# A change to a kernel

A Trainium2 kernel in raw Bass. Each change is traced through the code before it is run; then its result is given, and at the end why.

## The inputs

The reference program's inputs, by name, type and shape:

~~~text
x: float32 [2500, 256]
src: int32 [40000]
dst: int32 [40000]
edge_weight: float32 [40000]
L0_gnn_W0: float32 [256, 256]
L0_gnn_al0: float32 [8, 32]
L0_gnn_ar0: float32 [8, 32]
L0_gnn_b0: float32 [256]
L0_gnn_W1: float32 [256, 256]
L0_gnn_al1: float32 [8, 32]
L0_gnn_ar1: float32 [8, 32]
L0_gnn_b1: float32 [256]
L2_gnn_wn0: float32 [256, 512]
L2_gnn_wr0: float32 [256, 512]
L2_gnn_b0: float32 [512]
L2_gnn_wn1: float32 [512, 256]
L2_gnn_wr1: float32 [512, 256]
L2_gnn_b1: float32 [256]
L2_gnn_wn2: float32 [256, 128]
L2_gnn_wr2: float32 [256, 128]
L2_gnn_b2: float32 [128]
L2_gnn_dw0: float32 [128, 256]
L2_gnn_db0: float32 [256]
L2_gnn_dw1: float32 [256, 512]
L2_gnn_db1: float32 [512]
L2_gnn_dw2: float32 [512, 256]
L2_gnn_db2: float32 [256]
L3_gnn_W: float32 [4, 256, 64]
L3_gnn_a: float32 [4, 1, 128]
~~~

## The kernel

This version passes the check below. Parts that the changes do not touch are left out, as marked.

~~~python
import concourse.bass as bass
from concourse import mybir
from contextlib import ExitStack
P = 128
N = 2500
E = 40000
D = 256
NT = (N + P - 1) // P
NP = NT * P
LAST = N - (NT - 1) * P
NCH = (E + P - 1) // P
NG = (NCH + P - 1) // P
CENTRE = NP // 2
FAR = 1.0e6
BIG = float(2 ** 60)
LO = 2048.0
# ... lines 17 to 21 left out
class Chain:
    def __init__(self, eng, sem):
        self.eng, self.sem, self.base, self.n = eng, sem, 0, 0
    def __call__(self, ins):
        ins.then_inc(self.sem, 1)
        self.n += 1
        return ins
    def wait(self):
        self.eng.wait_ge(self.sem, self.base + self.n)
# ... lines 31 to 36 left out
def build(nc, x, src, dst, ew, gat0, gat1, sage, dec, gat3, out):
    f32, f16, bf16, i32 = mybir.dt.float32, mybir.dt.float16, mybir.dt.bfloat16, mybir.dt.int32
    ALU, ACT, AX = mybir.AluOpType, mybir.ActivationFunctionType, mybir.AxisListType
    ds = bass.ds
    top = ExitStack()
    with top:
        def sb(name, shape, dt, ctx=top):
            return ctx.enter_context(nc.sbuf_tensor(name, shape, dt))
        names = [0]
        used = []
        class Phase(ExitStack):
            def sb(self, name, shape, dt):
                names[0] += 1
                return self.enter_context(nc.sbuf_tensor(f"{name}_{names[0]}", shape, dt))
            def ps(self, name, shape, dt=f32):
                names[0] += 1
                return self.enter_context(nc.psum_tensor(f"{name}_{names[0]}", shape, dt))
            def sem(self, name):
                names[0] += 1
                handle = nc.alloc_semaphore(f"{name}_{names[0]}")
                self.callback(lambda: used.append(handle))
                return handle
            def __exit__(self, *failure):
                done = super().__exit__(*failure)
                if used and failure[0] is None:
                    nc.clear_and_free_semaphores(list(used))
                    nc.all_engine_barrier()
                    used.clear()
                return done
        C = sb("C", [P, NT * NP], f16)
        HB = sb("HB", [P, NT * 264], f32)
        R = sb("R", [P, NT * 528], f32)
        Rh = R[:, :].bitcast(f16)
        ident = sb("ident", [P, P], f32)
        ident16 = sb("ident16", [P, P], f16)
        padneg = sb("padneg", [P, 1], f32)
        eps = sb("eps", [P, 1], f32)
        rdeg = sb("rdeg", [P, NT], f32)
        XB = R[:, 0:NT * D]
        AB = sb("AB", [P, NT * 16], f32)
        hmax = sb("hmax", [P, NT], f32)
# ... lines 78 to 84 stand in the diff
        widx = sb("widx", [P, NG * P], i32, late_)
        ewT = sb("ewT", [P, NG * P], f32, late_)
        srcT = sb("srcT", [P, NG * P], f32, edge)
        dstT = sb("dstT", [P, NG * P], f32, edge)
        keyT = sb("keyT", [P, NG * P], f32, edge)
        wcell = sb("wcell", [P, NG * P], f32, edge)
        late = sb("late", [P, NG * P], f32, edge)
        dum = top.enter_context(nc.semaphore("dum"))
        def hold(eng, sem, value):
            eng.wait_ge(sem, value)
            eng.sem_inc(dum, 1)
        def chunk(value, most):
            return nc.s_assert_within(value, 0, most, skip_runtime_bounds_check_because=
                                      "a range of chunks starts below NCH and is at most NCH or four chunks long")
        def rows_in(eng, dest, dram, sem):
            eng.dma_start(dest[:, 0:(NT - 1) * D].rearrange("p (t f) -> p t f", f=D),
                          dram[0:(NT - 1) * P, :].rearrange("(t p) f -> p t f", p=P)).then_inc(sem, 16)
            eng.dma_start(dest[0:LAST, (NT - 1) * D:NT * D], dram[(NT - 1) * P:N, :]).then_inc(sem, 16)
        with Phase() as ph:
            raw = [ph.sb(f"raw{i}", [P, NG * P], dt) for i, dt in enumerate((i32, i32, f32))]
# ... lines 105 to 118 left out
            pst = [ph.ps(f"pst{i}", [P, P]) for i in range(4)]
            s_xz, s_set, s_in, s_rf, s_t, s_ev, s_lohi, s_all, s_iota, s_z, s_st, s_v = (
                ph.sem(n) for n in ("xz", "set", "in", "rf", "t", "ev", "lohi", "all", "iota", "z", "st", "v"))
            block = ph.enter_context(nc.Block())
            @block.gpsimd
            def _(g):
# ... lines 125 to 128 left out
                g.memset(ident[:, :], 0.0).then_inc(s_z, 1)
# ... lines 130 to 142 left out
                g.tensor_copy(ident16[:, :], ident[:, :]).then_inc(s_z, 1)
# ... lines 144 to 148 left out
            def _(sp):
                sp.wait_ge(s_set, 4)
                full = NCH - 1 - (NG - 1) * P
                for q, a in enumerate((src, dst, ew)):
                    for g in range(NG - 1):
                        sp.dma_start(raw[q][:, g * P:(g + 1) * P],
                                     a[g * P * P:(g + 1) * P * P].rearrange("(c j) -> c j", j=P)).then_inc(s_in, 16)
                    sp.dma_start(raw[q][0:full, (NG - 1) * P:NG * P],
                                 a[(NG - 1) * P * P:(NCH - 1) * P].rearrange("(c j) -> c j", j=P)).then_inc(s_in, 16)
                    sp.dma_start(raw[q][full:full + 1, (NG - 1) * P:(NG - 1) * P + E - (NCH - 1) * P],
                                 a[(NCH - 1) * P:E].rearrange("(c j) -> c j", c=1)).then_inc(s_in, 16)
# ... lines 160 to 165 left out
            def _(pe):
                pe.wait_ge(s_z, 6)
                pe.wait_ge(s_rf, 1)
                for n in range(4 * NG):
# ... lines 170 to 173 left out
                    pe.transpose(pst[n % 4][:, :], a[:, g * P:(g + 1) * P], ident[:, :]).then_inc(s_t, 1)
            @block.vector
            def _(v):
                ch = Chain(v, s_v)
                v.wait_ge(s_in, 16 * 3 * (NG + 1))
# ... lines 179 to 181 left out
                v.scalar_tensor_tensor(key[:, :], rf[0][:, :], float(4096), rf[1][:, :], ALU.mult,
                                       ALU.add).then_inc(s_rf, 1)
# ... lines 184 to 207 left out
                for n in range(4 * NG):
                    q, g = divmod(n, NG)
                    v.wait_ge(s_t, n + 1)
                    if q < 2:
                        v.tensor_scalar((srcT, dstT)[q][:, g * P:(g + 1) * P], pst[n % 4][:, :], -float(CENTRE),
                                        None, ALU.add).then_inc(s_ev, 1)
# ... lines 214 to 271 left out
        with Phase() as ph:
# ... lines 273 to 280 left out
            s_c, s_oh, s_used, s_out, s_same, s_late, s_abs, s_kdone = (
                ph.sem(n) for n in ("c", "oh", "used", "out", "same", "late", "abs", "kd"))
            s_key = [ph.sem(f"key{w}") for w in range(2)]
            s_x = ph.sem("x")
            block = ph.enter_context(nc.Block())
            PERBANK = 4
            NB = NT // PERBANK
# ... lines 288 to 291 left out
            def _(g):
# ... lines 293 to 299 left out
                with g.Fori(0, NT * DR // 2) as j:
                    for w in range(2):
# ... lines 302 to 308 left out
                        g.tensor_tensor(same[:, w, :, :], same[:, w, :, :],
                                        notlater[:, :].unsqueeze(1).to_broadcast([P, 4, P]), ALU.add).then_inc(s_same, 1)
# ... lines 311 to 321 left out
            def _(a):
                a.sem_inc(s_late, 8)
                a.sem_inc(s_kdone, 2)
                with a.Fori(0, NT // 2) as half:
                    for side in range(2):
# ... lines 327 to 340 left out
                        for b in SHARED + OWN:
                            dest = C[:, :].rearrange("p (s d) -> p s d", d=NP)[:, b * PERBANK:(b + 1) * PERBANK, ds(t * P, P)]
                            a.activation(dest, bank(b, side).rearrange("p (s d) -> p s d", d=P), ACT.Copy).then_inc(s_out, 1)
# ... lines 344 to 359 left out
            def _(pe):
                pe.sem_inc(s_used, 4)
                pe.sem_inc(s_out, NB + 1)
                with pe.Fori(0, NT // 2) as half:
                    for side in range(2):
# ... lines 365 to 367 left out
                        def four(i, opening):
                            for u in range(4):
                                pe.wait_ge(s_oh, (before + i) * 8 + u * 2 + 2)
                                for s in range(NT):
                                    b, q = divmod(s, PERBANK)
                                    first_ = opening and u == 0 and q == 0
                                    if first_ and b in [OWN[0]] + SHARED:
                                        pe.wait_ge(s_out, t * NB + 1 + (b in SHARED and 1 + SHARED.index(b)))
# ... lines 376 to 381 left out
        with Phase() as ph:
            s_w = ph.sem("w")
            block = ph.enter_context(nc.Block())
            @block.vector
            def _(v):
                v.scalar_tensor_tensor(widx[:, :], late[:, :], float(OOB), wcell[:, :], ALU.mult, ALU.add).then_inc(s_w, 1)
# ... lines 388 to 396 left out
        def bc(ap, shape):
            return ap.to_broadcast(shape)
        def norm_memory(ph):
            return {**{n: ph.sb(n, [P, w * NT], f32) for n, w in (("st", 6), ("mv", 2), ("sd", 1), ("nmr", 1))},
                    **{n: ph.sem(n) for n in ("s_add", "s_bn", "s_mv", "s_sd", "s_rs")}}
        def norm_vector(v, m, residual=None):
            for t in range(NT):
                tile = XB[:, t * D:(t + 1) * D]
                if residual is not None:
                    v.tensor_tensor(tile, tile, residual[:, t * D:(t + 1) * D], ALU.add).then_inc(m["s_add"], 1)
                    if t:
                        v.wait_ge(m["s_add"], t)
                        v.bn_stats(m["st"][:, (t - 1) * 6:t * 6], XB[:, (t - 1) * D:t * D]).then_inc(m["s_bn"], 1)
                else:
                    v.bn_stats(m["st"][:, t * 6:t * 6 + 6], tile).then_inc(m["s_bn"], 1)
            if residual is not None:
                v.wait_ge(m["s_add"], NT)
                v.bn_stats(m["st"][:, (NT - 1) * 6:NT * 6], tile).then_inc(m["s_bn"], 1)
            v.wait_ge(m["s_bn"], NT)
            for t in range(NT):
                last = v.bn_aggr(m["mv"][:, 2 * t:2 * t + 2], m["st"][:, 6 * t:6 * t + 6])
            last.then_inc(m["s_mv"], 1)
            v.wait_ge(m["s_sd"], 1)
            v.reciprocal(m["sd"][:, :], m["sd"][:, :]).then_inc(m["s_rs"], 1)
            v.wait_ge(m["s_rs"], 1)
            mean = m["mv"][:, :].rearrange("p (t c) -> p t c", c=2)[:, :, 0]
            v.scalar_tensor_tensor(m["nmr"][:, :], mean, -1.0, m["sd"][:, :], ALU.mult, ALU.mult).then_inc(m["s_rs"], 1)
        def norm_scalar(a, m):
            a.wait_ge(m["s_mv"], 1)
            var = m["mv"][:, :].rearrange("p (t c) -> p t c", c=2)[:, :, 1]
            a.activation(m["sd"][:, :], var, ACT.Sqrt, bias=eps[:, 0:1]).then_inc(m["s_sd"], 1)
            a.wait_ge(m["s_rs"], 2)
        def attention(gat, nh, dh, split, norm, sgn, AB, scatter):
            K = D // P
            W2 = D + 2 * nh
            ABv = AB[:, 0:NT * 2 * nh].rearrange("p (t c) -> p t c", c=2 * nh)
            with Phase() as ph:
                Wx = ph.sb("Wx", [P, K, W2], f32)
                av = ph.sb("av", [P, 2, D], f32)
# ... lines 436 to 448 stand in the diff
                    if split:
                        for h in range(nh):
                            sp.dma_start(Wx[:, :, h * dh:(h + 1) * dh],
                                         gat[0][h].rearrange("(k p) f -> p k f", p=P)).then_inc(s_w, 16)
                            for j in range(2):
                                sp.dma_start(av[:, 1 - j, h * dh:(h + 1) * dh],
                                             gat[1][h, :, j * dh:(j + 1) * dh].to_broadcast([P, dh])).then_inc(s_w, 16)
                    else:
                        sp.dma_start(Wx[:, :, 0:D], gat[0].rearrange("(k p) f -> p k f", p=P)).then_inc(s_w, 16)
# ... lines 458 to 469 stand in the diff
                            ch(v.tensor_tensor(prod[:, 2 * k + j, :], Wx[:, k, 0:D], av[:, j, :], ALU.mult))
                    ch.wait()
                    for k in range(K):
                        for j in range(2):
                            last = v.tensor_reduce(Wx[:, k, D + j * nh:D + (j + 1) * nh],
# ... lines 475 to 483 stand in the diff
                        hold(v, s_M, t + 1)
                        v.tensor_copy(xT[:, u, :], psT[u][:, :]).then_inc(s_xT, 1)
                    def result(t, u):
                        hold(v, s_M, t + 3)
                        v.tensor_copy(AB[:, ds(t * 2 * nh, 2 * nh)], psH[u][:, D:W2]).then_inc(s_out, 1)
# ... lines 489 to 499 stand in the diff
                        norm_scalar(a, m_)
                    with a.Fori(0, NT // 2) as i:
                        for u in range(2):
                            t = i * 2 + u
                            hold(a, s_T, t + 1)
                            if norm:
                                a.activation(xn[:, u, :], XB[:, ds(t * D, D)], ACT.Relu, bias=m_["nmr"][:, ds(t, 1)],
                                             scale=m_["sd"][:, ds(t, 1)]).then_inc(s_xn, 1)
                            else:
                                a.activation(xn[:, u, :], HB[:, ds(t * D, D)], ACT.Copy).then_inc(s_xn, 1)
                @block.tensor
                def _(pe):
                    pe.sem_inc(s_T, 2)
                    pe.sem_inc(s_M, 2)
                    pe.wait_ge(s_wx, 1)
                    def turn(t, u):
                        hold(pe, s_xn, t + 1)
                        hold(pe, s_xT, t + 1)
                        for k in range(K):
                            m = pe.transpose(psT[u][:, k * P:(k + 1) * P], xn[:, u, k * P:(k + 1) * P], ident[:, :])
# ... lines 520 to 536 stand in the diff
            VP = HB[:, :].bitcast(f16)[:, 0:NT * S2].rearrange("p (t l c) -> p t l c", l=2, c=S2 // 2)
            TH = NT * nh
            heads = Phase()
            with heads as hp:
                cB = hp.sb("cB", [P, TH], f32)
                cN = None if split else hp.sb("cN", [P, TH], f32)
                F1, F2 = hp.sb("F1", [P, TH], f32), hp.sb("F2", [P, TH], f32)
                TURNED = [t for t in range(NT) if not split or t % 5 in (1, 3)]
                VS = hp.sb("VS", [P, len(TURNED), 2, S2 // 2], f16) if split else None
                with Phase() as ph:
                    U, V = ph.sb("U", [P, TH], f32), ph.sb("V", [P, TH], f32)
                    XC, tt = ph.sb("XC", [P, TH], f32), ph.sb("tt", [P, TH], f32)
                    tt2 = ph.sb("tt2", [P, TH], f32)
                    top1, most = ph.sb("top1", [P, nh + 1], f32), ph.sb("most", [P, nh + 1], f32)
                    kap = ph.sb("kap", [P, 1], f32)
                    F = ph.sb("F", [P, 2, S2], f32)
                    s_vp, s_v, s_top, s_all, s_e, s_ex, s_fac, s_F, s_FV, s_hi, s_lo = (
                        ph.sem(n) for n in ("vp", "v", "top", "all", "e", "ex", "fac", "F", "FV", "hi", "lo"))
                    block = ph.enter_context(nc.Block())
                    th = lambda q: q[:, :].rearrange("p (t h) -> p t h", h=nh)
                    cv, rv = ABv[:, :, 0:nh], ABv[:, :, nh:2 * nh]
                    def side(eng, t, u, w, q, s_done):
                        Fv = F[:, u, :].rearrange("p (h w c) -> p h w c", w=2, c=cw)
                        Ht = HB[:, ds(t * D, D)].rearrange("p (h d) -> p h d", d=dh)
                        qt = q[:, ds(t * nh, nh)].unsqueeze(2)
                        hold(eng, s_lo, t + 1)
                        eng.tensor_tensor(Fv[:, :, w, 0:dh], Ht, qt.to_broadcast([P, nh, dh]), ALU.mult).then_inc(s_done, 1)
                        eng.tensor_copy(Fv[:, :, w, dh:cw], qt).then_inc(s_done, 1)
# ... lines 565 to 573 left out
                    def _(v):
                        ch = Chain(v, s_v)
                        ch(v.tensor_scalar(th(XC), cv, float(sgn), None, ALU.mult))
                        ch(v.tensor_scalar(th(cB), cv, BIG, None, ALU.mult))
                        if not split:
                            ch(v.tensor_scalar(th(cN), cv, -BIG, None, ALU.mult))
                        ch(v.tensor_reduce(top1[:, nh:nh + 1], hmax[:, :], AX.X, ALU.max))
                        ch.wait()
                        ch(v.tensor_scalar(XC[:, TH - nh:TH], XC[:, TH - nh:TH], padneg[:, 0:1], None, ALU.add))
                        ch.wait()
                        ch(v.tensor_reduce(top1[:, 0:nh], XC[:, :].rearrange("p (t h) -> p h t", h=nh), AX.X, ALU.max))
# ... lines 585 to 587 left out
                        A = most[:, 0:nh].unsqueeze(1).to_broadcast([P, NT, nh])
# ... lines 589 to 605 left out
                        v.tensor_scalar(kap[:, :], kap[:, :], TOP * LO, None, ALU.mult).then_inc(s_e, 1)
# ... lines 607 to 616 left out
                        def low(t, u):
                            hold(v, s_hi, t + 1)
                            v.scalar_tensor_tensor(UV[:, ds(t, 1), 1, :], UV[:, ds(t, 1), 0, :], -LO,
                                                   F[:, u, :].unsqueeze(1), ALU.mult, ALU.add).then_inc(s_lo, 1)
# ... lines 621 to 625 left out
                    def _(a):
                        a.wait_ge(s_e, 1)
# ... lines 628 to 636 left out
                        def plain(t, u):
                            if not split:
                                hold(a, s_lo, t + 3)
                                uv = Rh[:, ds(t * 2 * S2, 2 * S2)].rearrange("p (l h w c) -> p l h w c", l=2, w=2, c=cw)
                                vp = HB[:, :].bitcast(f16)[:, ds(t * S2, S2)].rearrange("p (l h c) -> p l h c", l=2, c=cw)
# ... lines 642 to 646 left out
                        if split:
                            a.wait_ge(s_lo, NT + 2)
                            uv = UV.rearrange("p t l (h w c) -> p t l h w c", w=2, c=cw)
                            for n, t in enumerate(TURNED):
                                a.activation(VS[:, n].rearrange("p l (h c) -> p l h c", c=cw), uv[:, t, :, :, 1], ACT.Copy,
                                             scale=-1.0).then_inc(s_vp, 1)
                PARTS = 4 if split else 2
                TP = NT // PARTS
                W = TP * P
                RG = 10
                NB = (RG + 2) // 3
                SG = 4
# ... lines 659 to 661 left out
                assert RG == TP * (2 if split else 1)
                with Phase() as ph:
                    rows = ph.sb("rows", [P, 2, W], f32)
                    Rm = ph.sb("Rm", [P, SG, W], bf16)
                    M = ph.sb("M", [P, SG, W], f16)
                    Mn = ph.sb("Mn", [P, SG, W], f16) if split else None
                    tl = ph.sb("tl", [P, RG, cw if split else 2 * cw], f32)
                    stash = None if split else ph.sb("stash", [P, TP, dh], f32)
                    q1 = ph.sb("q1", [P, TP, cw], f32)
                    rec = ph.sb("rec", [P, TP], f32)
                    if scatter:
                        wi, wv = ([ph.sb(f"{n}{w}", [P, 1], dt) for w in range(2)] for n, dt in (("wi", i32), ("wv", f32)))
                    XW = cw if split else 2 * cw
                    ps = [[ph.ps(f"ps{b}{j}", [P, 3 * 2 * XW]) for j in range(NB)] for b in range(2)]
                    s_row = [ph.sem(f"row{b}") for b in range(2)]
                    s_R, s_M, s_Mn, s_cut, s_P, s_E, s_tl, s_v, s_wc, s_wd = (
                        ph.sem(n) for n in ("R", "M", "Mn", "cut", "P", "E", "tl", "v", "wc", "wd"))
                    block = ph.enter_context(nc.Block())
                    def region(b, r, l0=0, l1=2):
                        return ps[b][r // 3][:, (r % 3) * 2 * XW + l0 * XW:(r % 3) * 2 * XW + l1 * XW]
                    def banks(b, l):
                        for j in range(NB):
                            n = min(3, RG - 3 * j)
                            yield 3 * j, n, ps[b][j][:, 0:n * 2 * XW].rearrange("p (r l c) -> p r l c", l=2, c=XW)[:, :, l, :]
                    ONE = TURNED
                    TWO = [s for s in range(NT) if s not in ONE]
                    def cut(eng, q, s, wait):
                        if s < 0:
# ... lines 690 to 695 stand in the diff
                            for p in range(PARTS):
# ... lines 697 to 703 stand in the diff
                    def parts_in_order(eng, steps, rest):
                        def body(h, opening):
                            for p in range(PARTS):
                                landed(eng, h, p)
                                steps(h, p, 0, SG)
                                before = (h, p - 1) if p else None if opening else (h - 1, PARTS - 1)
                                rest(h, p, before)
                        body(0, True)
                        return body
                    @block.scalar
                    def _(a):
                        def steps(h, p, s0, s1):
                            for s in range(s0, s1):
                                if s in on_act[p]:
                                    cut(a, h * PARTS + p, s - SG, hold)
                                    a.activation(Rm[:, s % SG, :], rows[:, p % 2, :], ACT.Relu,
                                                 bias=cB[:, ds(h + s * nh, 1)]).then_inc(s_R, 1)
                        def evacuate(h, p):
# ... lines 722 to 724 left out
                            for r, n, part in banks(p % 2, 1):
                                ins = a.activation(tl[:, r:r + n, :], part, ACT.Copy, scale=1 / LO)
                            ins.then_inc(s_tl, 1)
# ... lines 728 to 732 left out
                        with a.Fori(1, nh) as h:
                            body(h, False)
                        evacuate(nh - 1, PARTS - 1)
                    @block.vector
                    def _(v):
                        v.sem_inc(s_M, 2 * len(ONE))
# ... lines 739 to 741 left out
                        ch = Chain(v, s_v)
                        def low_part(h, p, s):
                            u = s % SG
                            v.wait_ge(s_cut, (h * PARTS + p) * len(TWO) + TWO.index(s) + 1)
                            Cs = C[:, s * NP + p * W:s * NP + (p + 1) * W]
                            v.tensor_tensor(Mn[:, u, :], Cs, M[:, u, :], ALU.subtract).then_inc(s_Mn, 1)
                        def steps(h, p, s0, s1, between=()):
                            between = list(between)
                            for s in range(s0, s1):
                                g, u = (h * PARTS + p) * NT + s, s % SG
                                Cs = C[:, s * NP + p * W:s * NP + (p + 1) * W]
                                if s in on_act[p]:
                                    v.wait_ge(s_R, compared(h, p, s) + 1)
                                    v.wait_ge(s_P, g + 1)
                                    v.tensor_tensor(M[:, u, :], Rm[:, u, :], Cs, ALU.min).then_inc(s_M if s in ONE else s_cut, 1)
                                else:
                                    v.wait_ge(s_P, g + 1)
                                    v.scalar_tensor_tensor(M[:, u, :], rows[:, p % 2, :], cN[:, ds(h + s * nh, 1)], Cs,
                                                           ALU.is_gt, ALU.mult).then_inc(s_M, 1)
# ... lines 761 to 767 left out
                        def evacuation(h, p):
# ... lines 769 to 772 left out
                            room = HB[:, 0:NT * nh * cw] if split else R[:, :]
                            room = room.rearrange("p (t c) -> p t c", t=NT)
                            held = not split and p == 0
                            o = stash[:, :, :] if held else room[:, p * TP:(p + 1) * TP, ds(h * cw, dh)]
                            def add():
# ... lines 778 to 784 left out
                            def both():
                                ch.wait()
                                v.tensor_tensor(q1[:, :, :], q1[:, :, :], xv, ALU.add).then_inc(s_E, 1)
# ... lines 788 to 814 left out
                    def _(pe):
                        pe.sem_inc(s_P, SG)
                        with pe.Fori(0, nh) as h:
                            for p in range(PARTS):
                                q = h * PARTS + p
                                hold(pe, s_E, q + 1)
                                for s in range(NT):
                                    cut(pe, q, s, lambda eng, sem, value: eng.wait_ge(sem, value))
                                    for r in range(RG):
# ... lines 824 to 829 left out
                                        if split and side and s in TURNED:
                                            m = pe.matmul(region(p % 2, r), C[:, s * NP + p * W + (r % TP) * P:][:, 0:P],
                                                          VS[:, TURNED.index(s), :, ds(h * cw, cw)], start=False, stop=True,
                                                          skip_group_check=True)
                                        if not split:
                                            both = region(p % 2, r).rearrange("p (l c) -> p l c", l=2)
                                            m = pe.matmul(both[:, :, cw:2 * cw], C[:, s * NP + p * W + r * P:][:, 0:P],
                                                          VP[:, s, :, ds(h * cw, cw)], start=False, stop=True,
# ... lines 838 to 859 left out
        def elu(source, dest, bias_dram, nh, twice, around=None, residual=None):
            cw = D // nh + 1
            TB = 4
            BW = TB * D
            NBAT = NT // TB
            with Phase() as ph:
                bias = ph.sb("bias", [P, D], f32)
                e = ph.sb("e", [P, 2, BW], f32)
                s_b, s_v, s_in, s_e, s_ee, s_o = (ph.sem(n) for n in ("b", "v", "in", "e", "ee", "o"))
                block = ph.enter_context(nc.Block())
                rounds = 2 if twice else 1
                y = lambda i: dest[:, i * BW:(i + 1) * BW]
                order = [(i, w) for j in range(0, NBAT + 1, 2) for w in range(rounds) for i in range(j, min(j + 2, NBAT))]
                @block.sync
                def _(sp):
                    if bias_dram is not None:
                        sp.dma_start(bias[:, :], bias_dram.rearrange("(a f) -> a f", a=1).to_broadcast([P, D])).then_inc(s_b, 16)
                if around:
                    around(ph, block, s_in, lambda i: (s_o, order.index((i, rounds - 1)) + 1))
                @block.vector
# ... lines 880 to 902 stand in the diff
                        v.wait_ge(s_e, n + 1)
                        more = residual is not None and w == rounds - 1
                        if more:
# ... lines 906 to 911 stand in the diff
                        v.wait_ge(s_v, n + 1)
                        if more:
                            v.scalar_tensor_tensor(y(i), e[:, n % 2, :], -1.0, y(i), ALU.add, ALU.add).then_inc(s_o, 1)
                        else:
                            v.tensor_tensor(y(i), y(i), e[:, n % 2, :], ALU.add).then_inc(s_o, 1)
                    for n in range(len(order) + 1):
                        late_take = n < len(order) and n and order[n][0] == order[n - 1][0]
                        if n < len(order) and not late_take:
                            take(n)
                        if n:
                            finish(n - 1)
                        if late_take:
                            take(n)
                @block.scalar
                def _(a):
                    for n in range(len(order)):
                        a.wait_ge(s_e, n + 1)
                        a.activation(e[:, n % 2, :], e[:, n % 2, :], ACT.Exp).then_inc(s_ee, 1)
        def load_residual(ph, block, read, done):
            s_z, s_in = ph.sem("z"), ph.sem("rows")
            @block.gpsimd
            def _(g):
# ... lines 934 to 936 left out
                rows_in(g, XB, x, s_in)
                g.wait_ge(s_in, 32)
        attention(gat0[0:3], 8, 32, False, True, 1, AB, True)
        elu(R[:, :], HB, gat0[3], 8, False)
        attention(gat1[0:3], 8, 32, False, False, 1, AB, False)
        elu(R[:, :], HB, gat1[3], 8, False, load_residual)
        late_.close()
        K = D // P
        with Phase() as ph:
            Wl = ph.sb("Wl", [P, K, D], f32)
            xn, xT = ph.sb("xn", [P, 2, D], f32), ph.sb("xT", [P, 2, D], f32)
            m_ = norm_memory(ph)
            psT = [ph.ps(f"psT{u}", [P, D]) for u in range(2)]
            psH = [ph.ps(f"psH{u}", [P, D]) for u in range(2)]
            s_w, s_xn, s_T, s_xT, s_M, s_out = (ph.sem(n) for n in ("w", "xn", "T", "xT", "M", "out"))
            block = ph.enter_context(nc.Block())
            @block.sync
            def _(sp):
                sp.dma_start(Wl[:, :, :], wd.rearrange("(k p c) a -> p k (c a)", p=P, c=D)).then_inc(s_w, 16)
            @block.vector
            def _(v):
                norm_vector(v, m_, residual=HB)
                v.sem_inc(s_out, 2)
                v.sem_inc(s_xT, 2)
                def turned(t, u):
                    hold(v, s_T, t + 3)
                    hold(v, s_M, t + 1)
                    v.tensor_copy(xT[:, u, :], psT[u][:, :]).then_inc(s_xT, 1)
                def result(t, u):
                    hold(v, s_M, t + 3)
                    v.tensor_tensor(XB[:, ds(t * D, D)], XB[:, ds(t * D, D)], psH[u][:, :], ALU.add).then_inc(s_out, 1)
# ... lines 968 to 972 left out
            def _(a):
                norm_scalar(a, m_)
                with a.Fori(0, NT // 2) as i:
                    for u in range(2):
                        t = i * 2 + u
                        hold(a, s_T, t + 1)
                        a.activation(xn[:, u, :], XB[:, ds(t * D, D)], ACT.Relu, bias=m_["nmr"][:, ds(t, 1)],
                                     scale=m_["sd"][:, ds(t, 1)]).then_inc(s_xn, 1)
            @block.tensor
            def _(pe):
                pe.sem_inc(s_T, 2)
                pe.sem_inc(s_M, 2)
                pe.wait_ge(s_w, 16)
                def turn(t, u):
# ... lines 987 to 990 left out
                    m.then_inc(s_T, 1)
                def product(t, u):
# ... lines 993 to 996 left out
                    m.then_inc(s_M, 1)
# ... lines 998 to 1009 left out
        def parts(w, source, scaled):
            SPv = SP[:, 0:NT * 2 * w].rearrange("p (t l c) -> p t l c", l=2, c=w)
            with Phase() as ph:
                PU = 4
                L = ph.sb("L", [P, PU, w], f32)
                lsc = ph.sb("lsc", [P, 1], f32)
                mx, mxa = ph.sb("mx", [P, 1], f32), ph.sb("mxa", [P, 1], f32)
                s_v, s_m, s_a, s_s, s_h, s_L, s_lo = (ph.sem(n) for n in ("v", "m", "a", "s", "h", "L", "lo"))
# ... lines 1018 to 1024 left out
                def _(v):
                    ch = Chain(v, s_v)
                    if scaled:
                        v.tensor_reduce(mx[:, :], source[:, 0:NT * w], AX.X, ALU.max, apply_absolute_value=True).then_inc(s_m, 1)
# ... lines 1029 to 1042 left out
                    with v.Fori(0, NT // PU) as i:
                        for u in range(PU):
                            t = i * PU + u
                            hold(v, s_lo, i * PU + 1)
                            v.tensor_scalar(L[:, u, :], source[:, ds(t * w, w)], lsc[:, 0:1], None, ALU.mult).then_inc(s_L, 1)
                        hold(v, s_L, i * PU + PU)
                        for u in range(PU):
                            t = i * PU + u
                            hold(v, s_h, t + 1)
                            v.scalar_tensor_tensor(SPv[:, ds(t, 1), 1, :], SPv[:, ds(t, 1), 0, :], -LO,
                                                   L[:, u, :].unsqueeze(1), ALU.mult, ALU.add).then_inc(s_lo, 1)
# ... lines 1054 to 1069 left out
        with Phase() as ph:
            m_ = norm_memory(ph)
            s_x, s_n = ph.sem("x"), ph.sem("n")
# ... lines 1073 to 1081 left out
            def _(a):
                norm_scalar(a, m_)
                for t in range(NT):
                    a.activation(HB[:, t * D:(t + 1) * D], XB[:, t * D:(t + 1) * D], ACT.Relu, bias=m_["nmr"][:, t:t + 1],
                                 scale=m_["sd"][:, t:t + 1]).then_inc(s_n, 1)
# ... lines 1087 to 1089 left out
        with Phase() as ph:
# ... lines 1091 to 1097 left out
            xT = ph.sb("xT", [P, 2, 4 * P], f32)
# ... lines 1099 to 1104 left out
            s_c, s_w, s_A, s_tl, s_own, s_mean, s_T, s_xT, s_1, s_hT, s_O, s_out, s_v = (
                ph.sem(n) for n in ("c", "w", "A", "tl", "own", "mean", "T", "xT", "1", "hT", "O", "out", "v"))
# ... lines 1107 to 1111 left out
            def _(sp):
                for j, w in enumerate((wn0, wr0)):
                    sp.dma_start(W0[:, j * K:(j + 1) * K, :], w.rearrange("(k p) f -> p k f", p=P)).then_inc(s_w, 16)
                for j, w in enumerate((wn1, wr1)):
                    sp.dma_start(W1[:, :, j * H1:(j + 1) * H1], w.rearrange("(k p) f -> p k f", p=P)).then_inc(s_w, 16)
                with nc.allow_non_contiguous_dma("a bias of 512 elements, one to a partition"):
                    sp.dma_start(b0c[:, :], b0.rearrange("(f p) -> p f", p=P)).then_inc(s_w, 16)
                sp.dma_start(b1r[:, :], b1.rearrange("(a f) -> a f", a=1).to_broadcast([P, H1])).then_inc(s_w, 16)
            @block.tensor
            def _(pe):
                pe.sem_inc(s_xT, 2)
# ... lines 1123 to 1130 left out
                def turn(t, u):
# ... lines 1132 to 1136 left out
                    m.then_inc(s_T, 1)
# ... lines 1138 to 1151 left out
                def first(t, u):
                    total(t, u)
                    pe.wait_ge(s_w, 16 * 6)
# ... lines 1155 to 1167 left out
            def _(a):
                a.sem_inc(s_T, 2)
# ... lines 1170 to 1177 left out
                def copies(t, u):
                    hold(a, s_T, t + 3)
                    a.activation(xT[:, u, :], psT[:, :], ACT.Copy).then_inc(s_xT, 1)
                    hold(a, s_1, t + 1)
                    hold(a, s_O, t + 1)
                    for f in range(F0):
                        ins = a.activation(hT[:, u, f * P:(f + 1) * P], ps1[:, f * P:(f + 1) * P], ACT.Relu, bias=b0c[:, f:f + 1])
                    ins.then_inc(s_hT, 1)
                def first(t, u):
                    own(t, u)
                    low(t, u)
                    a.wait_ge(s_w, 16 * 6)
# ... lines 1190 to 1195 left out
            def _(v):
                v.sem_inc(s_mean, 2)
                v.sem_inc(s_out, 2)
                def mean(t, u):
                    hold(v, s_tl, t + 1)
                    hold(v, s_xT, t + 1)
                    v.tensor_scalar(rdeg[:, ds(t, 1)], psD[u][:, :], 1.0, None, ALU.max).then_inc(s_v, 1)
                    v.tensor_tensor(xs[:, u, 0:D], psA[u][:, 0:D], tl[:, u, :], ALU.add).then_inc(s_v, 1)
                    hold(v, s_v, t * 4 + 2)
                    v.reciprocal(rdeg[:, ds(t, 1)], rdeg[:, ds(t, 1)]).then_inc(s_v, 1)
                    hold(v, s_v, t * 4 + 3)
                    v.tensor_scalar(xs[:, u, 0:D], xs[:, u, 0:D], rdeg[:, ds(t, 1)], 16 / TOP, ALU.mult, ALU.mult).then_inc(s_mean, 1)
                    v.sem_inc(s_v, 1)
                def results(t, u):
                    hold(v, s_O, t + 3)
                    v.tensor_copy(XB[:, ds(t * H1, H1)], psO[:, 0:H1]).then_inc(s_out, 1)
                    v.tensor_tensor(HB[:, ds(t * H1, H1)], psO[:, H1:2 * H1], b1r[:, :], ALU.add).then_inc(s_out, 1)
                def first(t, u):
                    mean(t, u)
                    v.wait_ge(s_w, 16 * 6)
# ... lines 1216 to 1221 left out
        with Phase() as ph:
            W2 = ph.sb("W2", [P, K, 2 * H2], f32)
# ... lines 1224 to 1226 left out
            xT = ph.sb("xT", [P, 2, D], f32)
# ... lines 1228 to 1230 left out
            s_w, s_A, s_tl, s_x, s_T, s_xT, s_O, s_out, s_v = (
                ph.sem(n) for n in ("w", "A", "tl", "x", "T", "xT", "O", "out", "v"))
            block = ph.enter_context(nc.Block())
            @block.sync
            def _(sp):
                for j, w in enumerate((wn2, wr2)):
                    sp.dma_start(W2[:, :, j * H2:(j + 1) * H2], w.rearrange("(k p) f -> p k f", p=P)).then_inc(s_w, 16)
                sp.dma_start(b2r[:, :], b2.rearrange("(a f) -> a f", a=1).to_broadcast([P, H2])).then_inc(s_w, 16)
            @block.tensor
            def _(pe):
                pe.sem_inc(s_xT, 2)
# ... lines 1242 to 1247 left out
                def turn(t, u):
# ... lines 1249 to 1252 left out
                    m.then_inc(s_T, 1)
# ... lines 1254 to 1259 left out
                def first(t, u):
                    total(t, u)
                    pe.wait_ge(s_w, 16 * 3)
# ... lines 1263 to 1272 left out
            def _(a):
# ... lines 1274 to 1278 left out
                def copy(t, u):
                    hold(a, s_T, t + 1)
                    hold(a, s_O, t + 1)
                    a.activation(xT[:, u, :], psT[u][:, :], ACT.Copy).then_inc(s_xT, 1)
# ... lines 1283 to 1287 left out
            def _(v):
                v.sem_inc(s_x, 2)
                v.sem_inc(s_out, 4)
                def layer(t, u):
                    hold(v, s_tl, t + 1)
                    hold(v, s_xT, t + 1)
                    v.tensor_tensor(xs[:, u, :], psA[u][:, 0:D], tl[:, u, :], ALU.add).then_inc(s_v, 1)
                    hold(v, s_v, t * 2 + 1)
                    v.scalar_tensor_tensor(xs[:, u, :], xs[:, u, :], rdk[:, ds(t, 1)], HB[:, ds(t * D, D)],
                                           ALU.mult, ALU.add).then_inc(s_v, 1)
                    hold(v, s_v, t * 2 + 2)
                    v.tensor_scalar(xs[:, u, :], xs[:, u, :], 0.0, None, ALU.max).then_inc(s_x, 1)
                def results(t, u):
                    hold(v, s_O, t + 3)
                    v.tensor_copy(XB[:, ds(t * H2, H2)], psO[u][:, 0:H2]).then_inc(s_out, 1)
                    v.tensor_tensor(HB[:, ds(t * D, H2)], psO[u][:, H2:2 * H2], b2r[:, :], ALU.add).then_inc(s_out, 1)
                def first(t, u):
                    layer(t, u)
                    v.wait_ge(s_w, 16 * 3)
# ... lines 1307 to 1312 left out
        with Phase() as ph:
# ... lines 1314 to 1320 left out
            xT = ph.sb("xT", [P, 2, H2], f32)
# ... lines 1322 to 1330 left out
            s_w, s_A, s_tl, s_x, s_T, s_xT, s_0, s_h0, s_1, s_h1, s_O, s_out, s_v, s_y = (
                ph.sem(n) for n in ("w", "A", "tl", "x", "T", "xT", "0", "h0", "1", "h1", "O", "out", "v", "y"))
            s_xr = [ph.sem(f"xr{u}") for u in range(2)]
            block = ph.enter_context(nc.Block())
            @block.sync
            def _(sp):
                sp.dma_start(E0[:, :], dw0).then_inc(s_w, 16)
                for w, m in ((E1, dw1), (E2, dw2)):
                    sp.dma_start(w[:, :, :], m.rearrange("(k p) f -> p k f", p=P)).then_inc(s_w, 16)
                with nc.allow_non_contiguous_dma("biases of 768 elements, one to a partition"):
                    for w, m in ((c0, db0), (c1, db1)):
                        sp.dma_start(w[:, :], m.rearrange("(f p) -> p f", p=P)).then_inc(s_w, 16)
                sp.dma_start(c2[:, :], db2.rearrange("(a f) -> a f", a=1).to_broadcast([P, D])).then_inc(s_w, 16)
                with sp.Fori(0, NT // 2) as i:
                    for u in range(2):
                        t = i * 2 + u
                        sp.wait_ge(s_out, t + 1)
# ... lines 1348 to 1358 left out
            def _(pe):
                pe.sem_inc(s_xT, 1)
# ... lines 1361 to 1368 left out
                def turn(t, u):
                    hold(pe, s_x, t + 3)
                    hold(pe, s_xT, t + 1)
                    pe.transpose(psT[:, :], xs[:, u, :], ident[:, :]).then_inc(s_T, 1)
# ... lines 1373 to 1392 left out
                def step(t, i, u, sums=True, layers=True, last=True):
# ... lines 1394 to 1405 left out
                    if not layers and sums:
                        pe.wait_ge(s_w, 16 * 6)
                three_deep(pe, step)
            @block.scalar
            def _(a):
# ... lines 1411 to 1417 left out
                def copy(t, u):
                    hold(a, s_T, t + 1)
                    hold(a, s_0, t + 1)
                    a.activation(xT[:, u, :], psT[:, :], ACT.Copy).then_inc(s_xT, 1)
                def relu0(t, u):
                    hold(a, s_0, t + 3)
                    hold(a, s_1, t + 1)
                    for f in range(G0 // P):
                        ins = a.activation(h0[:, u, f * P:(f + 1) * P], ps0[:, f * P:(f + 1) * P], ACT.Relu, bias=c0[:, f:f + 1])
                    ins.then_inc(s_h0, 1)
                def relu1(t, u):
                    hold(a, s_1, t + 3)
                    hold(a, s_O, t + 1)
                    for f in range(G1 // P):
                        ins = a.activation(h1[:, u, f * P:(f + 1) * P], ps1[u][:, f * P:(f + 1) * P], ACT.Relu, bias=c1[:, f:f + 1])
# ... lines 1433 to 1516 left out
        with Phase() as last:
            xr = last.sb("xr", [P, NT * D], f32)
            s_xr, s_res = last.sem("xr"), last.sem("res")
            def write_result(ph, block, read, done):
                @block.gpsimd
                def _(g):
                    g.dma_start(xr[:, :], xd[:, :]).then_inc(s_xr, 16)
                    TB = 4
# ... lines 1525 to 1550 left out
~~~

## The check

Each version is built for the chip and then run in the instruction-level simulator with its race detector on. The run must end, and the outputs must be finite and agree with the reference within bounds. A version can fail by a data race, a semaphore race, a deadlock, NaN or inf, wrong values, a read of memory that it has not written, or a refusal by the build. The simulator fills memory that was never written with NaN and refuses most reads of bytes that still belong to an earlier tile.

## Change 1, to the kernel above

~~~diff
--- before.py
+++ after.py
@@ -78,7 +78,7 @@
         table = sb("table", [1, 4 * NT], i32)
         wd = nc.dram_tensor("wd", [D * D, 1], f32, kind="Internal").ap()
         xd = nc.dram_tensor("xd", [P, NT * D], f32, kind="Internal").ap()
-        rowd = nc.dram_tensor("rowd", [8, NP], f32, kind="Internal").ap()
+        rowd = nc.dram_tensor("rowd", [NT * 16, P], f32, kind="Internal").ap()
         keyd = nc.dram_tensor("keyd", [NG * P, P], f32, kind="Internal").ap()
         late_ = ExitStack()
         edge = ExitStack()
@@ -436,13 +436,14 @@
                 prod = ph.sb("prod", [P, 2 * K, D], f32)
                 xn = ph.sb("xn", [P, 2, D], f32)
                 xT = ph.sb("xT", [P, 2, D], f32)
-                rT = ph.sb("rT", [nh, NP], f32)
+                blocks = [(b, min(P, NT * 2 * nh - b)) for b in range(0, NT * 2 * nh, P)]
+                rT = ph.sb("rT", [P, len(blocks) * P], f32)
                 m_ = norm_memory(ph) if norm else None
                 psT = [ph.ps(f"psT{u}", [P, D]) for u in range(2)]
                 psH = [ph.ps(f"psH{u}", [P, W2]) for u in range(2)]
-                psR = [ph.ps(f"psR{u}", [nh, P]) for u in range(2)]
-                s_w, s_wx, s_xn, s_T, s_xT, s_M, s_out, s_v, s_rd = (
-                    ph.sem(n) for n in ("w", "wx", "xn", "T", "xT", "M", "out", "v", "rd"))
+                psR = ph.ps("psR", [P, len(blocks) * P])
+                s_tR, s_rT, s_w, s_wx, s_xn, s_T, s_xT, s_M, s_out, s_v, s_rd = (
+                    ph.sem(n) for n in ("tR", "rT", "w", "wx", "xn", "T", "xT", "M", "out", "v", "rd"))
                 block = ph.enter_context(nc.Block())
                 @block.sync
                 def _(sp):
@@ -458,12 +459,15 @@
                         for j in range(2):
                             sp.dma_start(av[:, j, :], gat[1 + j].rearrange("(a h) d -> a (h d)", a=1)
                                          .to_broadcast([P, D])).then_inc(s_w, 16)
-                    sp.wait_ge(s_out, 4 * NT + 8)
-                    sp.dma_start(rowd[0:nh, :], rT[:, :]).then_inc(s_rd, 16)
-                    sp.wait_ge(s_rd, 16)
+                    sp.wait_ge(s_rT, len(blocks))
+                    for n, (b, w) in enumerate(blocks):
+                        sp.dma_start(rowd[b:b + w, :], rT[0:w, n * P:(n + 1) * P]).then_inc(s_rd, 16)
+                    sp.wait_ge(s_rd, 16 * len(blocks))
                 @block.vector
                 def _(v):
                     ch = Chain(v, s_v)
+                    if norm:
+                        norm_vector(v, m_)
                     v.wait_ge(s_w, 16 * (3 * nh if split else 3))
                     for k in range(K):
                         for j in range(2):
@@ -475,9 +479,7 @@
                                                    prod[:, 2 * k + j, :].rearrange("p (h d) -> p h d", d=dh), AX.X,
                                                    ALU.add)
                     last.then_inc(s_wx, 1)
-                    if norm:
-                        norm_vector(v, m_)
-                    v.sem_inc(s_out, 8)
+                    v.sem_inc(s_out, 6)
                     v.sem_inc(s_xT, 2)
                     def turned(t, u):
                         hold(v, s_T, t + 3)
@@ -489,11 +491,14 @@
                         v.tensor_copy(HB[:, ds(t * D, D)], psH[u][:, 0:D]).then_inc(s_out, 1)
                         v.tensor_reduce(hmax[:, ds(t, 1)], psH[u][:, 0:D], AX.X, ALU.max,
                                         apply_absolute_value=True).then_inc(s_out, 1)
-                        v.tensor_scalar(rT[:, ds(t * P, P)], psR[u][:, :], BIG, None, ALU.mult).then_inc(s_out, 1)
                     def step(t, before, u):
                         turned(t, u)
                         result(before, 1 - u)
                     skewed(v, turned, step, result)
+                    for n, (b, w) in enumerate(blocks):
+                        v.wait_ge(s_tR, len(blocks))
+                        v.tensor_scalar(rT[0:w, n * P:(n + 1) * P], psR[0:w, n * P:(n + 1) * P], BIG, None, ALU.mult
+                                        ).then_inc(s_rT, 1)
                 @block.scalar
                 def _(a):
                     if norm:
@@ -520,17 +525,17 @@
                         m.then_inc(s_T, 1)
                     def product(t, u):
                         hold(pe, s_xT, t + 3)
-                        hold(pe, s_out, t * 4 + 4)
+                        hold(pe, s_out, t * 3 + 3)
                         for k in range(K):
-                            pe.matmul(psH[u][:, :], xT[:, u, k * P:(k + 1) * P], Wx[:, k, :], start=k == 0, stop=k == K - 1)
-                        for k in range(K):
-                            m = pe.matmul(psR[u][:, :], Wx[:, k, D + nh:W2], xT[:, u, k * P:(k + 1) * P],
-                                          start=k == 0, stop=k == K - 1)
+                            m = pe.matmul(psH[u][:, :], xT[:, u, k * P:(k + 1) * P], Wx[:, k, :], start=k == 0, stop=k == K - 1)
                         m.then_inc(s_M, 1)
                     def step(t, before, u):
                         turn(t, u)
                         product(before, 1 - u)
                     skewed(pe, turn, step, product)
+                    pe.wait_ge(s_out, 3 * NT + 6)
+                    for n, (b, w) in enumerate(blocks):
+                        pe.transpose(psR[0:w, n * P:(n + 1) * P], AB[:, b:b + w], ident[:, :]).then_inc(s_tR, 1)
             cw = dh + 1
             S2 = nh * 2 * cw
             UV = Rh[:, 0:NT * 2 * S2].rearrange("p (t l c) -> p t l c", l=2, c=S2)
@@ -690,6 +695,7 @@
                             q, s = q - 1, s + NT
                         steps, sem = (ONE, s_M) if s in ONE else (TWO, s_Mn)
                         wait(eng, sem, (q + 2) * len(steps) + steps.index(s) + 1)
+                    row_terms = rowd[0:NT * 2 * nh, :].rearrange("(t c) j -> c t j", c=2 * nh)
                     @block.sync
                     def _(sp):
                         with sp.Fori(0, nh) as h:
@@ -697,7 +703,8 @@
                                 if TWO:
                                     hold(sp, s_Mn, (h * PARTS + p + 1) * len(TWO))
                                 sp.wait_ge(s_M, (h * PARTS + p + 1) * len(ONE))
-                                sp.dma_start(rows[:, p % 2, :], rowd[ds(h, 1), p * W:(p + 1) * W].to_broadcast([P, W])
+                                sp.dma_start(rows[:, p % 2, :].rearrange("p (t j) -> p t j", j=P),
+                                             row_terms[ds(h + nh, 1), p * TP:(p + 1) * TP, :].to_broadcast([P, TP, P])
                                              ).then_inc(s_row[p % 2], 16)
                     def landed(eng, h, p):
                         hold(eng, s_row[p % 2], (h * (PARTS // 2) + p // 2 + 1) * 16)
@@ -880,23 +887,26 @@
                 def _(v):
                     if bias_dram is not None:
                         v.wait_ge(s_b, 16)
+                    def heads_of(i):
+                        room = source.rearrange("p (t c) -> p t c", t=NT)[:, i * TB:(i + 1) * TB, 0:nh * cw]
+                        return room.rearrange("p t (h c) -> p t h c", c=cw)[:, :, :, 0:cw - 1]
+                    apart = lambda q: q.rearrange("p (t h c) -> p t h c", c=cw - 1, h=nh)
                     def take(n):
                         i, w = order[n]
+                        if n >= 2:
+                            v.wait_ge(s_o, n - 1)
+                        if w == 0 and bias_dram is None:
+                            for j in range(TB):
+                                ins = v.tensor_scalar(apart(e[:, n % 2, :])[:, j], heads_of(i)[:, j], 0.0, None, ALU.min)
+                            ins.then_inc(s_e, 1)
+                            return
                         if w == 0:
-                            yh = y(i).rearrange("p (t h c) -> p t h c", c=cw - 1, h=nh)
-                            room = source.rearrange("p (t c) -> p t c", t=NT)[:, i * TB:(i + 1) * TB, 0:nh * cw]
-                            src_ = room.rearrange("p t (h c) -> p t h c", c=cw)[:, :, :, 0:cw - 1]
                             for j in range(TB):
-                                if bias_dram is not None:
-                                    v.tensor_tensor(yh[:, j], src_[:, j], bias[:, :].rearrange("p (h c) -> p h c", c=cw - 1),
-                                                    ALU.add).then_inc(s_in, 1)
-                                else:
-                                    v.tensor_copy(yh[:, j], src_[:, j]).then_inc(s_in, 1)
+                                v.tensor_tensor(apart(y(i))[:, j], heads_of(i)[:, j],
+                                                bias[:, :].rearrange("p (h c) -> p h c", c=cw - 1), ALU.add).then_inc(s_in, 1)
                             v.wait_ge(s_in, (i + 1) * TB)
                         else:
                             v.wait_ge(s_o, order.index((i, 0)) + 1)
-                        if n >= 2:
-                            v.wait_ge(s_o, n - 1)
                         v.tensor_scalar(e[:, n % 2, :], y(i), 0.0, None, ALU.min).then_inc(s_e, 1)
                     def finish(n):
                         i, w = order[n]
@@ -906,6 +916,10 @@
                             v.wait_ge(residual[1], 16)
                             v.scalar_tensor_tensor(y(i), y(i), 0.0, residual[0][:, i * BW:(i + 1) * BW], ALU.max,
                                                    ALU.add).then_inc(s_v, 1)
+                        elif w == 0 and bias_dram is None:
+                            for j in range(TB):
+                                ins = v.tensor_scalar(apart(y(i))[:, j], heads_of(i)[:, j], 0.0, -1.0, ALU.max, ALU.add)
+                            ins.then_inc(s_v, 1)
                         else:
                             v.tensor_scalar(y(i), y(i), 0.0, -1.0, ALU.max, ALU.add).then_inc(s_v, 1)
                         v.wait_ge(s_ee, n + 1)
~~~

### Trace

1. Hunks in order.
- `rowd` goes from [8, NP] to [NT*16, P] = [320, 128].
- `rT` becomes [P, len(blocks)*P]; `psR` becomes one PSUM tensor; new semaphores `s_tR`, `s_rT`.
- SP waits on `s_rT` and stores `rT` block by block; `norm_vector` moves ahead of the `s_w` wait.
- The `s_out` seed goes from 8 to 6.
- The per-tile `rT` write leaves `result`; a tail loop scales `psR` into `rT`.
- PE waits `t * 3 + 3`, loses the `psR` matmuls, gains transposes of `AB` after `3 * NT + 6`.
- `row_terms` is a new view of `rowd`; the `rows` load uses it.
- `elu`: the `s_o` wait moves to the top of `take`; with no bias, `take` and `finish` read `source` directly and `s_in` is not incremented.

2. Shapes. NT = 20. For nh = 8, NT*2*nh = 320 and blocks = (0,128), (128,128), (256,64). `psR` is [128, 384] fp32, 1536 bytes, inside one 2 KiB bank. With two `psT` and two `psH` (272 fp32 = 1088 bytes) the phase needs at most 5 banks, against 6 before. `rT` falls from 10240 to 1536 bytes per partition. The third transpose takes `AB[:, 256:320]`, [128, 64], to `psR[0:64, 256:384]`, [64, 128], fp32 on both sides, with the fp32 `ident`. The `gat3` call is left out; for nh up to 8 the rows fit in 320.

3. `s_out` count. `result` now increments three times: AB, HB, hmax. After the seed of 6 and results 0..k the value is 6 + 3(k+1). `product(t)` overwrites `psH[u]`, last read by `result(t-2)`, whose completion gives 6 + 3(t-1) = 3t + 3. This equals `t * 3 + 3`: t=0 needs 3, t=1 needs 6 (both seeded), t=2 needs 9 (result 0), t=19 needs 60 (result 17). All increments come from VectorE in order. The final value is 6 + 60 = 66 = `3 * NT + 6`, so the wait is reached and never passed early.

4. Is `AB` complete before the transposes? Columns `ds(t * 2 * nh, 2 * nh)` for t = 0..19 cover 0..320 on all partitions, each write incrementing `s_out`; `pe.wait_ge(s_out, 3 * NT + 6)` orders the reads behind all of them.

5. Does VectorE read the `psR` bank while PE still writes it? The Trainium skill, PSUM — Partial Sum Buffer, states that two engines on one bank and quadrant collide even at disjoint columns. The tail loop waits `v.wait_ge(s_tR, len(blocks))` on every trip, that is 3, not n+1, so the first read follows the last transpose. The same page states that several transposes packed into one bank are sound because nothing accumulates. Reads `psR[0:w, ...]` match the written regions, including 64 partitions for block 2. PE's wait needs only `result` calls, which precede the tail loop on VectorE, so no cycle forms.

6. Store. `sp.wait_ge(s_rT, len(blocks))` is met by three VectorE increments; the DMAs read `rT[0:w, ...]`, the written part. They write disjoint rows of `rowd`, and `s_rd` is waited at the full 48. The readers are in a later phase.

7. Layout. `rowd[t*16 + c, j]` = BIG * AB[j, t*16 + c]. `row_terms[c, t, j]` is that element. Column c = h + nh of a tile is `psH` column D + nh + h, the product with `Wx[:, k, D + nh + h]`, which the removed matmul used as row h. Index h + nh runs 8..15, below 16. For PARTS = 2, TP = 10: p=1 loads tiles 10..19, nodes 1280..2559, the old `p * W:(p + 1) * W`. The source [1, TP, P] broadcasts to [P, TP, P], matching the destination view, with contiguous 512-byte runs. The values and order agree with the old row.

8. Moved `norm_vector`. It reads `XB`, loaded in an earlier phase, and uses its own semaphores; ScalarE's `norm_scalar` waits only on `s_mv` and `s_rs`. It shares no buffer with `prod` or `Wx`. `XB` is read by ScalarE after `s_rs` reaches 2, unchanged. PE merely gets `s_wx` later; ScalarE's `hold(a, s_T, t + 1)` is seeded for t = 0, 1 and blocks until PE turns.

9. `elu` with bias, both printed calls. NBAT = 5, order = (0,0)..(4,0). Only the `s_o` wait moved earlier. Issue sequence: take0, take1, finish0, take2, finish1. take(n) waits `s_o` >= n-1, produced by finish(n-2), already issued. `s_in` increments remain, so `load_residual` sees the same counts.

10. `elu` without bias, twice. Order: (0,0),(1,0),(0,1),(1,1),(2,0),(3,0),(2,1),(3,1),(4,0),(4,1). Only n=9 is `late_take`. take(n) at w=0 writes `e[:, n % 2]` after `s_o` >= n-1, the finish that read that slot; the early `return` comes after this wait because it was moved up. Each take still adds 1 to `s_e` and each finish 1 to `s_v`. Only the last of four instructions increments; the Trainium skill, PSUM — Partial Sum Buffer, gives VectorE's queue as strict FIFO, and `norm_vector` uses the same `last.then_inc` form. take2 = (0,1) waits `s_o` >= 1, finish0. take9 waits `s_o` >= 8 and then 9, after finish8 is issued. Arithmetic: exp(min(x,0)) + max(x,0) - 1, as before.

11. Can the later reads of `source` meet a write of `dest`? finish(n) now reads `heads_of(i)`, and writes `y(i)` without the old copy. If `source` and `dest` were one tensor, tile strides of 260 against 256 would put `y(i)` at or below the read positions, and the old copy had that same overlap with its own reads. The call is left out, so the pair of tensors is not shown. For split attention `room` is `HB`, and the printed calls keep source and dest apart.

12. Removed `s_in` increments without bias. The printed head of `write_result` loads `xr` under `s_xr` and takes `read` as an argument; its rest is left out. No printed line waits on `read` there. With `residual` and w == rounds-1, `more` reads `y(i)`; it is written by finish at w=0 when `twice` holds. With no bias, one round and a residual, `y(i)` would be read unwritten; the arguments of that call are left out.

13. Forecast. Every printed count closes: 66 on `s_out`, 3 on `s_tR` and `s_rT`, 48 on `s_rd`. The riskiest new access is VectorE's read of `psR` in the bank PE transposes into, closed by `v.wait_ge(s_tR, len(blocks))`. The open points are the unprinted last `elu` call and `write_result`, and no printed line shows a fault there. The version should pass.

Verdict before the run: it passes the check (chance of passing: 77 in 100).

### Result

The version passed the check.

## Why change 1 passed

A near version failed with a data race:

~~~text
PsumBankConflict: PSUM bank conflict (core 0): DVE READ(psR_73) and the earlier PE WRITE(psR_73) both use PSUM bank 4, partitions 0-31, and nothing orders them: the earlier instruction is PE instruction #7375 and engine DVE is only synchronized with PE instructions through #7373.
Prior Instruction I-2046 :  PE Matmult out=[dt.float32@psR_73_set+256:[[384, 64], [1, 128]]] in=[dt.float32@ident_set:[[128, 128], [1, 128]], dt.float32@AB_set+256:[[320, 128], [1, 64]]] start_tensor_calc=True stop_tensor_calc=True is_transpose=True tile_size=(128, 64) tile_position=(0, 0)  update:S[tR_74]++1
[cut]
~~~

From that version to this one:

~~~diff
--- before.py
+++ after.py
@@ -497,5 +497,5 @@
                     skewed(v, turned, step, result)
                     for n, (b, w) in enumerate(blocks):
-                        v.wait_ge(s_tR, n + 1)
+                        v.wait_ge(s_tR, len(blocks))
                         v.tensor_scalar(rT[0:w, n * P:(n + 1) * P], psR[0:w, n * P:(n + 1) * P], BIG, None, ALU.mult
                                         ).then_inc(s_rT, 1)
~~~

The tightest place is the new `psR`: [128, 384] fp32, 1536 bytes per partition, so the three transposed blocks share one 2 KiB bank. The Trainium skill, PSUM — Partial Sum Buffer, states the deciding rule: two engines on the same bank and quadrant at once collide, even at disjoint columns. `v.wait_ge(s_tR, len(blocks))` waits for 3 on every trip, so no VectorE read starts before the last transpose has completed.

The near version waited `n + 1`. The message names a DVE read of `psR_73` against I-2046, the transpose of `AB_set+256` into `psR_73_set+256` on 64 partitions, the third block. That write is PE #7375, and DVE was synchronized only through #7373, two instructions earlier, likely the first transpose. The read is then likely the n = 0 trip, columns 0 to 127, against a write to columns 256 to 383: different bytes, same bank 4, partitions 0-31.

The old code read `psR[u]` in `result` behind `hold(v, s_M, t + 3)`, with a separate tensor per slot and PE held by `s_out`. The new counts also close: three increments per tile, 6 + 60 = 66 = `3 * NT + 6`. The changed version was not run on a chip.

The trace in hindsight. Step 5 decided it, tying the shared bank to the wait of 3 on `s_tR`. Step 12 says "No printed line waits on `read` there", which holds, but it rested on the left-out body of `write_result`. Step 2's `gat3` bound and step 11's source and dest pair also rested on left-out calls, and step 8 took the load of `XB` from unprinted lines. The pass settles, for the simulator only, that the last `elu` call neither reads `y(i)` unwritten nor hangs on the dropped `s_in` increments.

To carry over. To carry over: when a change packs several PE outputs into one PSUM tensor that fits a single bank, check that the VectorE or ScalarE reader is ordered behind every PE write to that bank and quadrant that is not itself held behind the read, not only behind the write of its own columns.
